# A change to a kernel

A Trainium2 kernel in raw Bass. Each change is traced through the code before it is run; then its result is given, and at the end why.

## The inputs

From the reference program:

~~~python
kernel_name = 'mk_perceiver_d1_seqx_r8_dd0bd0'
~~~

The reference program's inputs, by name, type and shape:

~~~text
x: float32 [32, 64, 128]
ctx_512: float32 [32, 1601, 64]
L0_xattn_ln1_g: float32 [128]
L0_xattn_ln1_b: float32 [128]
L0_xattn_ln2_g: float32 [128]
L0_xattn_ln2_b: float32 [128]
L0_xattn_a1_wq: float32 [16, 128, 32]
L0_xattn_a1_wk: float32 [16, 128, 32]
L0_xattn_a1_wv: float32 [16, 128, 32]
L0_xattn_a1_li1_w: float32 [512, 128]
L0_xattn_a1_li1_b: float32 [128]
L0_xattn_a1_lnx_g: float32 [128]
L0_xattn_a1_lnx_b: float32 [128]
L0_xattn_a1_lny_g: float32 [128]
L0_xattn_a1_lny_b: float32 [128]
L0_xattn_a1_ln3_g: float32 [128]
L0_xattn_a1_ln3_b: float32 [128]
L0_xattn_a1_li2_w: float32 [128, 512]
L0_xattn_a1_li2_b: float32 [512]
L0_xattn_a1_li3_w: float32 [512, 128]
L0_xattn_a1_li3_b: float32 [128]
L0_xattn_a2_wq: float32 [16, 128, 32]
L0_xattn_a2_wk: float32 [16, 64, 32]
L0_xattn_a2_wv: float32 [16, 64, 32]
L0_xattn_a2_li1_w: float32 [512, 128]
L0_xattn_a2_li1_b: float32 [128]
L0_xattn_a2_lnx_g: float32 [128]
L0_xattn_a2_lnx_b: float32 [128]
L0_xattn_a2_lny_g: float32 [64]
L0_xattn_a2_lny_b: float32 [64]
L0_xattn_a2_ln3_g: float32 [128]
L0_xattn_a2_ln3_b: float32 [128]
L0_xattn_a2_li2_w: float32 [128, 512]
L0_xattn_a2_li2_b: float32 [512]
L0_xattn_a2_li3_w: float32 [512, 128]
L0_xattn_a2_li3_b: float32 [128]
L0_attn_Wq: float32 [128, 128]
L0_attn_bq: float32 [128]
L0_attn_Wk1: float32 [128, 128]
L0_attn_bk1: float32 [128]
L0_attn_Wv: float32 [128, 128]
L0_attn_bv: float32 [128]
L0_attn_Wk2: float32 [128, 128]
L0_attn_bk2: float32 [128]
L0_attn_Wp: float32 [128, 128]
L0_attn_bp: float32 [128]
L0_ffn_shared_w1: float32 [256, 128]
L0_ffn_shared_w2: float32 [128, 256]
L0_ffn_expert_w1: float32 [8, 256, 128]
L0_ffn_expert_w2: float32 [8, 128, 256]
L0_ffn_router_w: float32 [8, 128]
L0_ffn_ln_gamma: float32 [128]
L0_ffn_ln_beta: float32 [128]
~~~

## The kernel

This version passes the check below. Parts that the changes do not touch are left out, as marked.

~~~python
from contextlib import ExitStack
import concourse.bass as bass
from concourse import mybir
F32 = mybir.dt.float32
F16 = mybir.dt.float16
ALU = mybir.AluOpType
ACT = mybir.ActivationFunctionType
AX = mybir.AxisListType
P = 128
B, S, C = 32, 64, 128
T, CY = 1601, 64
H, D = 16, 32
TOK = B * S
GROUPS = 4
GB = B // GROUPS
GT = GB * S // P
GN = GB * S
FF = 4 * C
FT = FF // P
HL, DL = 16, 8
NE, FE = 8, 256
NX = NE + 1
# ... lines 23 to 26 left out
TJ = (T + P - 1) // P
# ... lines 28 to 30 left out
EARLY = B - GB
class Chain:
    def __init__(self, eng, sem, base):
        self.eng, self.sem, self.base, self.n = eng, sem, base, 0
    def __call__(self, ins):
        self.n += 1
        ins.then_inc(self.sem, 1)
        self.eng.wait_ge(self.sem, self.base + self.n)
def spread(ap, shape):
    return ap.unsqueeze(len(ap.shape)).broadcast_to(shape)
def perceiver_kernel(nc, a, out):
    with ExitStack() as whole:
        def sb(name, shape, dt=F32, scope=whole):
            return scope.enter_context(nc.sbuf_tensor(name, shape, dt))
        ps = whole.enter_context(nc.psum_tensor("banks", [P, 8, 512], F32))
# ... lines 46 to 48 left out
        w["minus_half"] = sb("minus_half", [P, 16])
# ... lines 50 to 64 left out
        w["value_fold"] = sb("value_fold", [P, H // 2, C])
        w["qkvz"] = sb("qkvz", [P, 4, C])
        w["wp"] = sb("wp", [P, C])
        w["upto"] = sb("upto", [P, P])
        w["before"] = sb("before", [P, P])
        w["prev"] = sb("prev", [P, P])
        w["next"] = sb("next", [P, P])
# ... lines 72 to 74 left out
        w["t2T"] = sb("t2T", [P, 2 * NX, P])
# ... lines 76 to 79 left out
        w["x3"] = sb("x3", [P, TOK // P, C])
# ... lines 81 to 92 left out
        w["attended"] = sb("attended", [P, B, 512])
# ... lines 94 to 98 left out
def prepare_weights(nc, a, w, ps, sb):
    with ExitStack() as ctx:
        sem = lambda n: ctx.enter_context(nc.semaphore("p_" + n))
# ... lines 102 to 122 left out
        dve_steps = sem("dve_steps")
# ... lines 124 to 141 left out
        with nc.Block() as block:
            @block.sync
            def _(sp):
                xv = a["x"].rearrange("(i b) s c -> (b s) i c", b=2)
# ... lines 146 to 209 left out
            def _(pool):
# ... lines 211 to 213 left out
                def keep(name, op, base, pattern, mult, fill=0.0, ap=None):
# ... lines 215 to 220 left out
                    pool.tensor_tensor(rstd[:, k, cols], var[:, k, cols], w["minus_half"][:, 0:GT], ALU.pow).then_inc(rstd_ready, 1)
# ... lines 222 to 254 left out
            def _(dve):
                step = Chain(dve, dve_steps, 0)
                four = lambda t, q: t[:, GT * q:GT * q + GT, :]
                def moments(k, q, src):
# ... lines 259 to 270 left out
                def apply(k, q, src):
# ... lines 272 to 280 left out
                    step(nc.vector.tensor_tensor(four(w["x3"], q), four(n0, q), wide_row(w, "L0_xattn_ln1_b"), ALU.add))
# ... lines 282 to 321 left out
            def _(pe):
# ... lines 323 to 325 left out
                for n, (kind, k) in enumerate(items):
# ... lines 327 to 331 left out
                    if kind == "turn_wide":
                        flat = wide[k][:, :, :].rearrange("p (q r) d -> p q (r d)", q=4)
                        for q in range(4):
                            last = nc.tensor.transpose(four[:, q, :], flat[:, q, :], ident[:, :])
                    elif kind == "turn_narrow":
                        pe.wait_ge(scaled, 2)
                        flat = narrow_g[k][:, :, :].rearrange("p (q r) d -> p q (r d)", q=4)
                        for q in range(4):
                            last = nc.tensor.transpose(bank[:, CY * q:CY * q + CY], flat[:, q, :], ident[0:CY, 0:CY])
                    elif kind == "value_bias":
                        pe.wait_ge(vec_in, vec_n[0])
                        flat = narrow["a2_wv"][:, :, :].rearrange("p (q r) d -> p q (r d)", q=4)
# ... lines 344 to 364 left out
class Norms:
    def __init__(self, nc, sb, var_ready, rstd_ready, per, tag, tiles=GT):
# ... lines 367 to 371 left out
    def moments(self, dve, step, src, twice=False):
# ... lines 373 to 381 left out
    def apply(self, dve, g, k, dst, src):
# ... lines 383 to 390 left out
    def on_pool(self, pool, g, k, minus_half):
        pool.wait_ge(self.var_ready, g * self.per + (k + 1))
        pool.tensor_tensor(self.rstd[:, :], self.var[:, :], minus_half[:, 0:self.tiles], ALU.pow).then_inc(self.rstd_ready, 1)
# ... lines 394 to 396 left out
def latent_self_attention(nc, a, w, ps, sb):
    with ExitStack() as ctx:
        sem = lambda n: ctx.enter_context(nc.semaphore("s_" + n))
        n0 = sb("n0", [P, GT, C])
        xo = sb("xo", [P, GT, C])
        x3 = sb("x3_group", [P, GT, C])
# ... lines 403 to 407 left out
        att = sb("att", [P, 2, H // 4, P])
# ... lines 409 to 413 left out
        hid = sb("hid", [P, FT, GN])
        dve_steps = sem("dve_steps")
# ... lines 416 to 426 left out
        NORMS = 3
        norms = Norms(nc, sb, var_ready, rstd_ready, NORMS, "s")
        pairs = GT
        QUERY, KEY, VALUE, ITEMS = 0, 4, 8, 12
        TURN, SUMS = 7, 6
# ... lines 432 to 451 left out
        def passes(engine, order, walk, between=lambda x: None):
# ... lines 453 to 472 left out
        with nc.Block() as block:
# ... lines 474 to 478 left out
            def _(pool):
                def walk(order, x):
                    for stage, p in order:
                        if stage == "mask":
                            pool.wait_ge(normed, x * pairs + (p + 1))
                            pool.tensor_tensor(prob[:, p, :, :], prob[:, p, :, :],
                                               w["later"][:, :].unsqueeze(1).broadcast_to([P, H, S]), ALU.mult).then_inc(masked, 1)
                        elif stage == "power3":
                            norms.on_pool(pool, x, 0, w["minus_half"])
                        else:
                            norms.on_pool(pool, x - 1, 1 if stage == "power4" else 2, w["minus_half"])
# ... lines 490 to 498 left out
            def _(dve):
                tt = nc.vector.tensor_tensor
                four = lambda b: ps[:, b, :].rearrange("p (i c) -> p i c", i=GT)
                THIS, LATE = 14, 6
                def walk(order, x):
                    y = x - 1
                    step, late = Chain(dve, dve_steps, x * THIS), Chain(dve, late_steps, y * LATE)
# ... lines 506 to 560 left out
            def _(act):
# ... lines 562 to 566 left out
                def walk(order, x):
                    for stage, p in order:
                        if stage == "exp":
                            act.wait_ge(shifted, x * pairs + (p + 1))
                            act.activation(prob[:, p, :, :], prob[:, p, :, :], ACT.Exp, scale=SCORE_SCALE).then_inc(exped, 1)
                        elif stage == "probs":
                            act.wait_ge(probs_turned, x * pairs + (p + 1))
                            if p >= 2:
                                act.wait_ge(summed, x * pairs + (p - 1))
                            act.copy(probT[:, p % 2, :, :], ps[:, HID:HID + 2, :].rearrange("p k (h s) -> p (k h) s", s=P)).then_inc(probT_ready, 1)
                        elif stage == "att":
                            act.wait_ge(summed, x * pairs + (p + 1))
                            if p >= 2:
                                act.wait_ge(attended_pair, x * pairs + (p - 1))
                            act.copy(att[:, p % 2, :, :], ps[:, TURN, :].rearrange("p (k s) -> p k s", s=P)).then_inc(att_ready, 1)
                        elif stage == "features":
                            act.wait_ge(items_filled, (x + 1) * ITEMS)
                            features(x + 1)
                        elif stage == "item":
                            act.wait_ge(items_filled, (x + 1) * ITEMS + (p + 1))
                            for dst, src in item_parts(p)[0]:
                                last = act.copy(dst, src)
                            last.then_inc(items_by_act, 1)
                        elif stage == "turn3":
                            act.wait_ge(n3_turned, x)
                            act.activation(h3T[:, :], ps[:, TURN, :], ACT.Identity, scale=vec("a1_ln3_g"), bias=vec("a1_ln3_b")).then_inc(h3_ready, 1)
                        elif stage == "hid":
                            act.wait_ge(hid_filled, (x - 1) * FT + (p + 1))
                            act.activation(hid[:, p, :], ps[:, HID + p % 2, :], ACT.Gelu, bias=w["li2_b"]["a1"][:, p:p + 1]).then_inc(hid_ready, 1)
                        elif stage == "turnq":
                            act.wait_ge(q_turned, x)
                            act.activation(w["xqT"][:, bass.ds((x - 1) * GN, GN)], ps[:, TURN, :], ACT.Identity, scale=vec("a2_lnx_g"),
                                           bias=vec("a2_lnx_b")).then_inc(q_taken, 1)
# ... lines 600 to 603 left out
            def _(pe):
                ident = w["ident"]
                def turn(src, done):
# ... lines 607 to 609 left out
                def walk(order, x):
                    y = x - 1
                    for stage, p in order:
# ... lines 613 to 643 left out
                        elif stage == "turn_probs":
# ... lines 645 to 647 left out
                            flat = prob[:, p, :, :].rearrange("p (k j) t -> p k (j t)", j=2)
# ... lines 649 to 695 left out
class Context:
    def __init__(self, nc, a, w, sb, sem):
        self.nc, self.a, self.w = nc, a, w
        flat = w["keys"][:, :, :, :, :].rearrange("p q b r t -> p (q b r t)")
        size = TJ * CY
        cut = lambda n, k: flat[:, size * n:size * (n + k)]
# ... lines 702 to 716 left out
        self.dve_steps, self.high_ready = sem("dve_steps"), sem("high_ready")
# ... lines 718 to 736 left out
        pool.tensor_tensor(self.rstd[:, :], self.var[:, :], self.w["minus_half"][:, 0:TJ], ALU.pow).then_inc(self.pool_steps, 1)
# ... lines 738 to 748 left out
        for tiles, high, low in places:
            m = tiles.stop - tiles.start
            pool.tensor_tensor(self.parts[:, high, :], n[:, tiles, :], spread(self.ones[:, tiles], [P, m, CY]), ALU.mult).then_inc(self.high_ready, 1)
        for k, (tiles, high, low) in enumerate(places):
# ... lines 753 to 764 left out
def cross_attention(nc, a, w, ps, sb):
    RING, SCORE, SUM = 4, 0, 7
    HELD = 4
    SUMS_AFTER = {2: (0, 1), 4: (2, 3), 6: (4, 5), 8: (6, 7), 10: (8, 9), 12: (10, 11, 12)}
    with ExitStack() as ctx:
        sem = lambda n: ctx.enter_context(nc.semaphore("c_" + n))
# ... lines 771 to 783 left out
        den_in, den_inv, inv_in = sem("den_in"), sem("den_inv"), sem("inv_in")
# ... lines 785 to 787 left out
        low = room[:, 2 * NX * FE:3 * NX * FE].bitcast(F16)
# ... lines 789 to 795 left out
        turn = [("turn", 0), ("turn", 1)]
# ... lines 797 to 803 left out
        def schedule(i, last):
            ahead1, ahead2 = not (last and i == HB - 1), not (last and i >= HB - 2)
            before, behind = [[] for _ in range(TJ)], [[] for _ in range(TJ)]
# ... lines 807 to 835 left out
        with nc.Block() as block:
# ... lines 837 to 892 left out
            def _(dve):
# ... lines 894 to 962 left out
                def compare(n):
                    tt = nc.vector.tensor_tensor
# ... lines 965 to 991 left out
            def _(act):
                act.sem_inc(exp_done, 2)
                act.sem_inc(sum_out, 1)
                def high(n, base, k, slot):
                    act.wait_ge(ring_filled, base + (n + 1))
                    v = q_hi[:, slot:slot + 2, :].rearrange("p b (h s) -> p h b s", h=H)[:, 4 * k:4 * k + 4, :, :]
                    act.copy(v, ps[:, RING + n % 3, :].rearrange("p (h b s) -> p h b s", h=4, b=2)).then_inc(hi_done, 1)
                def sums_out(x):
                    act.wait_ge(summed, x * TJ + (TJ + HELD))
                    act.copy(w["attended"][:, bass.ds(x, 1), :].rearrange("p o n -> p (o n)"), ps[:, SUM, :]).then_inc(sum_out, 1)
# ... lines 1002 to 1036 left out
            def _(pe):
                pe.sem_inc(summed, HELD)
                def put(ring, item, x, slot):
# ... lines 1040 to 1074 left out
                    if kind == "turn" and item[1] == 1:
# ... lines 1076 to 1078 left out
                for item in first:
                    if item[0] == "turn2":
                        put(ring, ("turn", item[1]), 1, 1)
# ... lines 1082 to 1085 left out
                def put_ahead(ring, item, x, i):
                    n = 2 if item[0] in ("turn", "query") else 1
# ... lines 1088 to 1116 left out
                def one_pass(g, last):
                    ring = Ring(g * ITEMS + FIRST)
                    for i in range(HB):
                        x = g * HB + i
                        pe.wait_ge(rows_in, x * 32 + 32)
                        for j, (early, late) in enumerate(schedule(i, last)):
# ... lines 1123 to 1127 left out
                            for item in late:
                                put_ahead(ring, item, x, i)
                with pe.Fori(0, PASSES - 1) as g:
                    one_pass(g, False)
                one_pass(PASSES - 1, True)
def finish_tokens(nc, a, out, w, ps, sb):
    with ExitStack() as ctx:
        sem = lambda n: ctx.enter_context(nc.semaphore("f_" + n))
        HELD = 4
# ... lines 1137 to 1146 stand in the diff
        hT_parts = sb("hT_parts", [P, 2, GN], F16)
        hid = flat[:, GB * 512:GB * 512 + FT * GN].rearrange("p (f n) -> p f n", f=FT)
        qkvz = flat[:, GB * 512 + FT * GN:].rearrange("p (i k c) -> p i k c", i=GT, k=4)
        q2 = sb("q2", [P, GT, C])
        q2b = sb("q2b", [P, GT, C])
# ... lines 1152 to 1158 stand in the diff
        shifted_l = sb("shifted_l", [P, GT, NE])
        exp_l = sb("exp_l", [P, GT, NE])
        den_l = sb("den_l", [P, GT])
# ... lines 1162 to 1189 stand in the diff
        ov = out.rearrange("(i b) s c -> (b s) i c", b=2)
        vec = lambda n: w["vec"][:, w["vec_of"][n]:w["vec_of"][n] + 1]
        banks4 = lambda b: ps[:, b, :].rearrange("p (i c) -> p i c", i=GT)
        up = lambda *ns: [("up", n) for n in ns]
# ... lines 1194 to 1211 stand in the diff
                for half in range(2):
                    row, place = denominators(w, half, EARLY, B)
                    sp.dma_start(place, row).then_inc(den_in, 16)
                sp.dma_start(x0[:, :, :], xv[:, 0:GT, :]).then_inc(x0_in, 16)
                sp.wait_ge(den_inv, 1)
                for half in range(2):
                    row, place = denominators(w, half, EARLY, B)
                    sp.dma_start(row, place).then_inc(inv_in, 16)
# ... lines 1220 to 1230 stand in the diff
                step = Chain(pool, pool_steps, 0)
                step(pool.memset(both[:, :], 0.0))
# ... lines 1233 to 1264 stand in the diff
                dve.sem_inc(acc_done, 2)
                dve.wait_ge(const_filled, 1)
                i = w["row_of"]["L0_xattn_a2_li1_b"]
                tt(out_bias[:, 0, :], ps[:, SUMS, 0:C], w["row"][:, i, :], ALU.add).then_inc(fold_ready, 1)
                nc.vector.memset(w["value_fold"][0:1, :, :], 0.0).then_inc(fold_ready, 1)
                nc.vector.memset(w["value_fold"][CY:CY + 1, :, :], 0.0).then_inc(fold_ready, 1)
                late = w["den"][:, :, EARLY * 512 // P:]
# ... lines 1272 to 1293 stand in the diff
                            elif n == 2:
                                dve.wait_ge(lin_done, x + 1)
                                step(tt(xo[:, :, :], xo[:, :, :], banks4(SUMS), ALU.add))
                            norms.moments(dve, step, xo, twice=n == 2)
                        elif kind == "apply":
                            norms.apply(dve, x, n, n0, xo).then_inc(norm_ready, 1)
                            if n == 0:
# ... lines 1301 to 1307 stand in the diff
                               w["qkvz_b"][:, :, :].rearrange("p k c -> p (k c)"), ALU.add).then_inc(qkvz_ready, 1)
                        elif kind == "prev":
                            dve.wait_ge(prev_filled, x + 1)
                            step(nc.vector.tensor_scalar(q2b[:, :, :], banks4(TURN), float(DL) ** -0.5, None, ALU.mult))
                            step(nc.vector.tensor_scalar(q2[:, :, :], q2b[:, :, :], 0.02, None, ALU.mult))
                            tt(q2[:, :, :], q2[:, :, :], q2b[:, :, :], ALU.min).then_inc(q2_ready, 1)
                            dve.wait_ge(shifted_up, x + 1)
                            dve.wait_ge(qkvz_ready, x * GT + GT)
                            dve.wait_ge(q2_ready, x + 1)
                        elif kind == "sum":
                            half = arg[1]
                            dve.wait_ge(half_summed, x * 4 * GT + (2 * n + half + 1))
                            q = qkvz[:, n, 0, :] if n < GT else q2[:, n - GT, :]
                            hh = HL // 2
                            four = lambda t: t.rearrange("p (h e d) -> p h e d", e=DL, d=DL)
                            qs = q.rearrange("p (h d) -> p h d", d=DL)[:, hh * half:hh * half + hh, :].unsqueeze(2).broadcast_to([P, hh, DL, DL])
                            tt(four(prods[:, 512 * half:512 * half + 512]), four(ps[:, RING + half, :]), qs, ALU.mult).then_inc(sums_read, 1)
                            if half == 1:
                                dve.wait_ge(sums_read, x * 4 * GT + (2 * n + 2))
                                dst = o1[:, n, :] if n < GT else o2[:, n - GT, :]
                                nc.vector.tensor_reduce(dst, prods.rearrange("p (c d) -> p c d", d=DL), AX.X, ALU.add).then_inc(contracted, 1)
                                dve.wait_ge(contracted, x * 2 * GT + (n + 1))
                                if n < GT:
                                    tt(err[:, n, :], ps[:, SUMS, C * n:C * n + C], o1[:, n, :], ALU.subtract).then_inc(err_ready, 1)
                        elif kind == "y":
                            tt(n0[:, :, :], o1[:, :, :], o2[:, :, :], ALU.add).then_inc(norm_ready, 1)
                            step(tt(xo[:, :, :], xo[:, :, :], wide_row(w, "L0_attn_bp"), ALU.add))
                        elif kind == "low":
# ... lines 1336 to 1378 stand in the diff
                            affine = {0: dict(scale=vec("L0_xattn_a2_ln3_g"), bias=vec("L0_xattn_a2_ln3_b")),
                                      3: dict(scale=vec("L0_ffn_ln_gamma"), bias=vec("L0_ffn_ln_beta"))}.get(n, {})
                            act.activation(hT[:, :] if n == 3 else nT[:, :], ps[:, TURN, :], ACT.Identity, **affine).then_inc(nT_ready, 1)
                            if n == 3:
                                act.wait_ge(nT_ready, x * TURNS + 4)
                                act.copy(hT_parts[:, 0, :], hT[:, :]).then_inc(high_ready, 1)
                        elif kind == "hid":
                            act.wait_ge(hid_filled, x * FT + (n + 1))
                            act.activation(hid[:, n, :], ps[:, RING + n % 2, :], ACT.Gelu, bias=w["li2_b"]["a2"][:, n:n + 1]).then_inc(hid_ready, 1)
                        elif kind == "prev":
# ... lines 1389 to 1395 stand in the diff
                            act.wait_ge(up_filled, y * 2 * NX + (n + 1))
                            if e >= HELD:
                                act.wait_ge(down_filled, y * NX + (e - HELD + 1))
                            act.activation(act1[:, e % HELD, k, :], ps[:, k, :], ACT.Silu, scale=w["s1"][:, n:n + 1]).then_inc(up_ready, 1)
                        elif kind in ("t1", "t2"):
                            each, done = 8 if kind == "t1" else 4, arg[1]
                            m = min(each, 2 * NX - each * n)
                            bank = ps[:, done % 4, :]
# ... lines 1404 to 1413 stand in the diff
                pe.wait_ge(both_ready, 1)
# ... lines 1415 to 1450 stand in the diff
                                                            start=(f == 0), stop=(f == FT - 1))
                            last.then_inc(mlp_done, 1)
                        elif kind == "next":
                            nc.tensor.matmul(ps[:, SUMS, :], w["next"][:, :], n0[:, :, :].rearrange("p i c -> p (i c)"), start=True, stop=True).then_inc(shifted_up, 1)
# ... lines 1455 to 1460 stand in the diff
                                             start=True, stop=True).then_inc(qkvz_filled, 1)
                        elif kind == "prev":
                            pe.wait_ge(qkvz_ready, x * GT + GT)
                            nc.tensor.matmul(ps[:, TURN, :], w["prev"][:, :], qkvz[:, :, 0, :], start=True, stop=True).then_inc(prev_filled, 1)
                        elif kind == "sum":
                            half = arg[1]
                            if half == 0:
                                pe.wait_ge(pairs_ready, x * 2 * GT + (n + 1))
                            if n >= 1:
                                pe.wait_ge(sums_read, x * 4 * GT + (2 * n + half - 1))
                            tri = w["upto"] if n < GT else w["before"]
                            nc.tensor.matmul(ps[:, RING + half, :], tri[:, :], pairs[:, n % 2, 512 * half:512 * half + 512],
                                             start=True, stop=True).then_inc(half_summed, 1)
                        elif kind == "lin":
                            pe.wait_ge(nT_ready, x * TURNS + 3)
                            for i in range(GT):
# ... lines 1477 to 1489 stand in the diff
                            for part in range(2):
                                last = nc.tensor.matmul(ps[:, n % 2, :], w["t1T"][:, n, :], hT_parts[:, part, :], start=(part == 0), stop=(part == 1))
                            last.then_inc(up_filled, 1)
# ... lines 1493 to 1498 stand in the diff
                                                            start=(k == 0), stop=(k == 1))
                            last.then_inc(down_filled, 1)
                        elif kind in ("t1", "t2"):
                            each, done = 8 if kind == "t1" else 4, arg[1]
                            if done >= 4:
                                pe.wait_ge(w_placed, done - 3)
                            bank = ps[:, done % 4, :]
                            for k in range(min(each, 2 * NX - each * n)):
# ... lines 1507 to 1518 stand in the diff
    import concourse.bacc as bacc
# ... lines 1520 to 1530 left out
~~~

## The check

Each version is built for the chip and then run in the instruction-level simulator with its race detector on. The run must end, and the outputs must be finite and agree with the reference within bounds. A version can fail by a data race, a semaphore race, a deadlock, NaN or inf, wrong values, a read of memory that it has not written, or a refusal by the build. The simulator fills memory that was never written with NaN and refuses most reads of bytes that still belong to an earlier tile.

## Change 1, to the kernel above

~~~diff
--- before.py
+++ after.py
@@ -1137,10 +1137,10 @@
         both = sb("both", [P, P])
         out_bias = sb("out_bias", [P, 1, C])
         flat = w["keys"][:, :, :, :, :].rearrange("p q b r t -> p (q b r t)")
-        att = flat[:, 0:GB * 512].rearrange("p (b h s) -> p b h s", b=GB, s=S)
+        spare = flat[:, 0:GB * 512].rearrange("p (b n) -> p b n", b=GB)
         x0 = sb("x0", [P, GT, C])
         added = sb("added", [P, GT, C])
-        xo = sb("xo", [P, GT, C])
+        xo2 = sb("xo2", [P, 2, GT, C])
         n0 = sb("n0", [P, GT, C])
         nT = sb("nT", [P, GN])
         hT = sb("hT", [P, GN])
@@ -1152,7 +1152,6 @@
         err = sb("err", [P, GT, C])
         o1 = sb("o1", [P, GT, C])
         o2 = sb("o2", [P, GT, C])
-        spare = att[:, :, :, :].rearrange("p b h s -> p b (h s)")
         pairs = spare[:, 0:4, :].rearrange("p (u k) n -> p u (k n)", u=2)
         prods = spare[:, 4:6, :].rearrange("p k n -> p (k n)")
         logit_max = sb("logit_max", [P, GT])
@@ -1162,28 +1161,27 @@
         top = sb("top", [P, GT])
         rank = sb("rank", [P, GT, NE])
         best = sb("best", [P, GT])
-        gate = sb("gate", [P, GT, NE])
+        gate2 = sb("gate2", [P, 2, GT, NE])
         act1 = sb("act1", [P, HELD, 2, GN])
         acc = sb("acc", [P, GT, C])
         x0_in, den_in, den_inv, inv_in = sem("x0_in"), sem("den_in"), sem("den_inv"), sem("inv_in")
         dve_steps, pool_steps = sem("dve_steps"), sem("pool_steps")
         both_ready, const_filled, fold_ready = sem("both_ready"), sem("const_filled"), sem("fold_ready")
         var_ready, rstd_ready = sem("var_ready"), sem("rstd_ready")
-        inv_spread, att_out, projected, added_ready = sem("inv_spread"), sem("att_out"), sem("projected"), sem("added_ready")
+        inv_spread, att_out, projected, kept, added_ready = sem("inv_spread"), sem("att_out"), sem("projected"), sem("kept"), sem("added_ready")
         norm_ready, turned, nT_ready = sem("norm_ready"), sem("turned"), sem("nT_ready")
         high_ready, low_ready = sem("high_ready"), sem("low_ready")
         hid_filled, hid_ready, mlp_done = sem("hid_filled"), sem("hid_ready"), sem("mlp_done")
         qkvz_filled, qkvz_ready = sem("qkvz_filled"), sem("qkvz_ready")
         shifted_up, prev_filled, q2_ready, sig_ready = sem("shifted_up"), sem("prev_filled"), sem("q2_ready"), sem("sig_ready")
         pairs_ready, half_summed, sums_read, contracted = sem("pairs_ready"), sem("half_summed"), sem("sums_read"), sem("contracted")
-        err_ready, lin_done = sem("err_ready"), sem("lin_done")
+        err_ready, lin_done, added_read = sem("err_ready"), sem("lin_done"), sem("added_read")
         logits_filled, logits_shifted, logits_exped = sem("logits_filled"), sem("logits_shifted"), sem("logits_exped")
         up_filled, up_ready, down_filled, acc_done, out_stored = (
             sem("up_filled"), sem("up_ready"), sem("down_filled"), sem("acc_done"), sem("out_stored"))
         w_turned, w_placed = sem("w_turned"), sem("w_placed")
         norms = Norms(nc, sb, var_ready, rstd_ready, 3, "f")
         TURNS = 4
-        STEPS = 20
         INV = float(C) ** -0.5
         RING, SUMS, TURN = 4, 6, 7
         xv = a["x"].rearrange("(i b) s c -> (b s) i c", b=2)
@@ -1194,18 +1192,39 @@
         down = lambda e: [("down", e)]
         several = lambda kind, *ns: [(kind, n) for n in range(*ns)]
         halves = lambda *ns: [("sum", n, h) for n in range(*ns) for h in range(2)]
-        BODY = up(0, 1) + several("inv", 0, 4) + down(0) + several("inv", 4, GB) + several("proj", GT)
-        BODY += [("moments", 0)] + up(2, 3, 4, 5) + [("apply", 0)] + down(1) + [("turn", 0)] + up(6)
-        BODY += several("hid", FT) + up(7, 8) + [("mlp",)]
-        BODY += [("moments", 1)] + up(9, 10) + down(2) + [("apply", 1)] + down(3) + [("turn", 1), ("next",)] + several("qkvz", GT) + up(11) + [("prev",)]
-        BODY += halves(0, 1) + up(12) + halves(1, 2) + up(13) + halves(2, 4) + down(4) + halves(4, 6) + up(14) + halves(6, 8) + [("y",)]
-        BODY += up(15) + [("turn", 2)] + up(16) + [("lin",), ("moments", 2)] + up(17) + down(5) + [("apply", 2), ("turn", 3)]
-        BODY += down(6) + [("low",)] + down(7) + down(8) + [("logits",)]
-        before = [s for s in BODY if s[0] not in ("up", "down")]
-        experts = [s for s in BODY if s[0] in ("up", "down")]
         T1 = [("t1", q, q) for q in range(3)]
         T2 = [("t2", q, q + 3) for q in range(5)]
-        opening = [t for pair in zip(before[:8], T1 + T2) for t in pair] + before[8:]
+        OPENING = [t for pair in zip(several("inv", GB), T1 + T2) for t in pair] + several("proj", GT) + [("keep",)]
+        late = lambda e: [("late", e)]
+        BODY = [("moments", 0)] + several("inv", 0, 2) + late(6) + [("apply", 0)] + late(7) + [("turn", 0), ("logits",)] + several("hid", FT) + late(8) + [("mlp",)]
+        BODY += [("moments", 1)] + several("inv", 2, 5) + [("apply", 1)] + several("inv", 5, 6) + [("turn", 1), ("next",)] + several("inv", 6, GB)
+        BODY += several("qkvz", GT) + up(0, 1) + [("prev",)] + up(2, 3)
+        BODY += halves(0, 1) + up(4, 5) + halves(1, 2) + up(6, 7) + halves(2, 3) + down(0) + halves(3, 4) + up(8, 9) + halves(4, 5) + [("proj", 0)]
+        BODY += halves(5, 6) + [("proj", 1)] + halves(6, 7) + [("proj", 2)] + halves(7, 8) + [("y",), ("proj", 3)] + down(1) + [("keep",), ("turn", 2)]
+        BODY += up(10, 11) + [("lin",), ("moments", 2)] + down(2) + up(12, 13) + [("apply", 2)] + down(3) + up(14, 15) + down(4) + up(16, 17)
+        BODY += [("turn", 3), ("low",)] + down(5)
+        TAIL = late(6) + late(7) + [("logits",)] + late(8) + up(0, 1, 2, 3)
+        TAIL += [s for e in range(NX) for s in down(e) + up(*range(2 * e + 4, min(2 * e + 6, 2 * NX)))]
+        EXPERTS = ("up", "down", "logits")
+        AHEAD = ("inv", "proj", "keep")
+        def program():
+            for step in OPENING:
+                yield step[0], 0, None, step[1:]
+            for x in range(GROUPS):
+                for kind, *arg in BODY:
+                    if kind == "late":
+                        if x >= 2:
+                            yield "down", None, x - 2, arg
+                    elif kind in AHEAD:
+                        if x < GROUPS - 1:
+                            yield kind, x + 1, None, arg
+                    elif kind not in EXPERTS or x:
+                        yield kind, x, x - 1, arg
+            for kind, *arg in TAIL:
+                if kind == "late":
+                    yield "down", None, GROUPS - 2, arg
+                else:
+                    yield kind, None, GROUPS - 1, arg
         with nc.Block() as block:
             @block.sync
             def _(sp):
@@ -1220,11 +1239,11 @@
                 def store(y):
                     sp.wait_ge(acc_done, y * NX + (NX + 2))
                     sp.dma_start(ov[:, bass.ds(y * GT, GT), :], acc[:, :, :]).then_inc(out_stored, 16)
-                with sp.Fori(0, GROUPS - 1) as y:
-                    sp.wait_ge(added_ready, y + 1)
-                    sp.dma_start(x0[:, :, :], xv[:, bass.ds((y + 1) * GT, GT), :]).then_inc(x0_in, 16)
+                for y in range(GROUPS):
+                    if y < GROUPS - 1:
+                        sp.wait_ge(added_ready, y + 1)
+                        sp.dma_start(x0[:, :, :], xv[:, (y + 1) * GT:(y + 2) * GT, :]).then_inc(x0_in, 16)
                     store(y)
-                store(GROUPS - 1)
                 sp.wait_ge(out_stored, 16 * GROUPS)
             @block.gpsimd
             def _(pool):
@@ -1233,32 +1252,30 @@
                 step(pool.memset(both[0:1, :], 1.0))
                 pool.memset(both[CY:CY + 1, :], 1.0).then_inc(both_ready, 1)
                 pool.wait_ge(both_ready, 1)
-                def walk(x):
-                    for kind, *arg in before:
-                        if kind == "proj" and arg[0] == 0:
+                for kind, x, y, arg in program():
+                    if kind == "moments":
+                        norms.on_pool(pool, x, arg[0], w["minus_half"])
+                        if arg[0] == 0:
                             pool.wait_ge(x0_in, x * 16 + 16)
-                            pool.tensor_tensor(added[:, :, :], x0[:, :, :], w["x3"][:, bass.ds(x * GT, GT), :], ALU.add).then_inc(added_ready, 1)
-                        elif kind == "moments":
-                            norms.on_pool(pool, x, arg[0], w["minus_half"])
-                        elif kind == "sum" and arg[1] == 0:
-                            n = arg[0]
-                            i = n % GT
-                            if n < GT:
-                                pool.wait_ge(qkvz_ready, x * GT + (i + 1))
-                            else:
-                                pool.wait_ge(err_ready, x * GT + (i + 1))
-                            if n >= 2:
-                                pool.wait_ge(half_summed, x * 4 * GT + (2 * n - 2))
-                            if n == GT:
-                                pool.wait_ge(sig_ready, x + 1)
-                            key = qkvz[:, i, 1 if n < GT else 3, :].rearrange("p (h d) -> p h d", d=DL)
-                            val = (qkvz[:, i, 2, :] if n < GT else err[:, i, :]).rearrange("p (h e) -> p h e", e=DL)
-                            o = pairs[:, n % 2, :].rearrange("p (h e d) -> p h e d", e=DL, d=DL)
-                            pool.tensor_tensor(o, key.unsqueeze(2).broadcast_to([P, HL, DL, DL]), spread(val, [P, HL, DL, DL]),
-                                               ALU.mult).then_inc(pairs_ready, 1)
-                walk(0)
-                with pool.Fori(0, GROUPS - 1) as y:
-                    walk(y + 1)
+                            if x:
+                                pool.wait_ge(added_read, x)
+                            pool.tensor_tensor(added[:, :, :], x0[:, :, :], w["x3"][:, x * GT:x * GT + GT, :], ALU.add).then_inc(added_ready, 1)
+                    elif kind == "sum" and arg[1] == 0:
+                        n = arg[0]
+                        i = n % GT
+                        if n < GT:
+                            pool.wait_ge(qkvz_ready, x * GT + (i + 1))
+                        else:
+                            pool.wait_ge(err_ready, x * GT + (i + 1))
+                        if n >= 2:
+                            pool.wait_ge(half_summed, x * 4 * GT + (2 * n - 2))
+                        if n == GT:
+                            pool.wait_ge(sig_ready, x + 1)
+                        key = qkvz[:, i, 1 if n < GT else 3, :].rearrange("p (h d) -> p h d", d=DL)
+                        val = (qkvz[:, i, 2, :] if n < GT else err[:, i, :]).rearrange("p (h e) -> p h e", e=DL)
+                        o = pairs[:, n % 2, :].rearrange("p (h e d) -> p h e d", e=DL, d=DL)
+                        pool.tensor_tensor(o, key.unsqueeze(2).broadcast_to([P, HL, DL, DL]), spread(val, [P, HL, DL, DL]),
+                                           ALU.mult).then_inc(pairs_ready, 1)
             @block.vector
             def _(dve):
                 tt = nc.vector.tensor_tensor
@@ -1272,22 +1289,25 @@
                 dve.wait_ge(den_in, 32)
                 nc.vector.reciprocal(late, late).then_inc(den_inv, 1)
                 dve.wait_ge(fold_ready, 3)
-                def walk(schedule, x, y=None):
-                    step = Chain(dve, dve_steps, x * STEPS)
-                    for kind, *arg in schedule:
+                def walk():
+                    step = Chain(dve, dve_steps, 0)
+                    for kind, x, y, arg in program():
                         n = arg[0] if arg else None
+                        xo = xo2[:, (y if kind in EXPERTS else x) % 2, :, :]
                         if kind == "inv":
                             dve.wait_ge(inv_spread, x * GB + (n + 1))
-                            tt(att[:, n, :, :].rearrange("p h s -> p (h s)"), w["attended"][:, bass.ds(x * GB + n, 1), :].rearrange("p o n -> p (o n)"),
-                               ps[:, RING + n % 2, :], ALU.mult).then_inc(att_out, 1)
+                            att = w["attended"][:, x * GB + n, :]
+                            tt(att, att, ps[:, RING + n % 2, :], ALU.mult).then_inc(att_out, 1)
                         elif kind == "proj" and n == 0:
-                            if schedule is BODY:
-                                dve.wait_ge(acc_done, y * NX + 3)
-                            step(tt(xo[:, :, :], w["x3"][:, bass.ds(x * GT, GT), :], out_bias[:, :, :].broadcast_to([P, GT, C]), ALU.add))
+                            if x >= 2:
+                                dve.wait_ge(acc_done, (x - 2) * NX + 3)
+                            step(tt(xo[:, :, :], w["x3"][:, x * GT:x * GT + GT, :], out_bias[:, :, :].broadcast_to([P, GT, C]), ALU.add))
+                        elif kind == "keep":
+                            dve.wait_ge(projected, x * GT + GT)
+                            tt(xo[:, :, :], xo[:, :, :], banks4(TURN), ALU.add).then_inc(kept, 1)
                         elif kind == "moments":
                             if n == 0:
-                                dve.wait_ge(projected, x * GT + GT)
-                                step(tt(xo[:, :, :], xo[:, :, :], banks4(SUMS), ALU.add))
+                                dve.wait_ge(kept, x + 1)
                             elif n == 1:
                                 dve.wait_ge(mlp_done, x + 1)
                                 step(tt(xo[:, :, :], xo[:, :, :], banks4(SUMS), ALU.add))
@@ -1301,7 +1321,8 @@
                                 dve.wait_ge(norm_ready, x * TURNS + 1)
                                 step(tt(xo[:, :, :], xo[:, :, :], wide_row(w, "L0_xattn_a2_li3_b"), ALU.add))
                                 dve.wait_ge(added_ready, x + 1)
-                                step(tt(xo[:, :, :], xo[:, :, :], added[:, :, :], ALU.add))
+                                tt(xo[:, :, :], xo[:, :, :], added[:, :, :], ALU.add).then_inc(added_read, 1)
+                                dve.wait_ge(added_read, x + 1)
                         elif kind == "qkvz":
                             dve.wait_ge(qkvz_filled, x * GT + (n + 1))
                             tt(qkvz[:, n, :, :].rearrange("p k c -> p (k c)"), ps[:, RING + n % 2, :],
@@ -1336,43 +1357,36 @@
                             dve.wait_ge(high_ready, x + 1)
                             tt(hT_parts[:, 1, :], hT[:, :], hT_parts[:, 0, :], ALU.subtract).then_inc(low_ready, 1)
                         elif kind == "logits":
-                            dve.wait_ge(logits_filled, x + 1)
+                            dve.wait_ge(logits_filled, y + 1)
                             logits = ps[:, SUMS, 0:GT * NE].rearrange("p (i e) -> p i e", i=GT)
                             step(nc.vector.tensor_reduce(logit_max[:, :], logits, AX.X, ALU.max))
                             tt(shifted_l[:, :, :], logits, spread(logit_max[:, :], [P, GT, NE]), ALU.subtract).then_inc(logits_shifted, 1)
-                            dve.wait_ge(logits_shifted, x + 1)
+                            dve.wait_ge(logits_shifted, y + 1)
                             step(nc.vector.tensor_scalar(rank[:, :, :], shifted_l[:, :, :], 0.0, None, ALU.is_equal))
                             step(tt(rank[:, :, :], rank[:, :, :], w["iota_down"][:, :].unsqueeze(1).broadcast_to([P, GT, NE]), ALU.mult))
                             step(nc.vector.tensor_reduce(best[:, :], rank[:, :, :], AX.X, ALU.max))
                             step(tt(rank[:, :, :], rank[:, :, :], spread(best[:, :], [P, GT, NE]), ALU.is_equal))
-                            dve.wait_ge(logits_exped, x + 1)
+                            dve.wait_ge(logits_exped, y + 1)
                             step(nc.vector.tensor_reduce(den_l[:, :], exp_l[:, :, :], AX.X, ALU.add))
                             step(nc.vector.reciprocal(top[:, :], den_l[:, :]))
-                            step(tt(gate[:, :, :], rank[:, :, :], spread(top[:, :], [P, GT, NE]), ALU.mult))
+                            step(tt(gate2[:, y % 2, :, :], rank[:, :, :], spread(top[:, :], [P, GT, NE]), ALU.mult))
                         elif kind == "down":
                             dve.wait_ge(down_filled, y * NX + (n + 1))
                             if n == 0:
+                                if y:
+                                    dve.wait_ge(out_stored, y * 16)
                                 tt(acc[:, :, :], xo[:, :, :], banks4(2), ALU.add).then_inc(acc_done, 1)
                             else:
                                 dve.wait_ge(acc_done, y * NX + (n + 2))
                                 for i in range(GT):
                                     last = nc.vector.scalar_tensor_tensor(out=acc[:, i, :], in0=ps[:, 2 + n % 2, C * i:C * i + C],
-                                                                          scalar=gate[:, i, n - 1:n], in1=acc[:, i, :], op0=ALU.mult, op1=ALU.add)
+                                                                          scalar=gate2[:, y % 2, i, n - 1:n], in1=acc[:, i, :], op0=ALU.mult, op1=ALU.add)
                                 last.then_inc(acc_done, 1)
-                    if schedule is not experts:
-                        assert step.n == STEPS, step.n
-                    if schedule is BODY:
-                        dve.wait_ge(out_stored, y * 16 + 16)
-                    elif schedule is before:
-                        dve.wait_ge(dve_steps, x * STEPS + STEPS)
-                walk(before, 0)
-                with dve.Fori(0, GROUPS - 1) as y:
-                    walk(BODY, y + 1, y)
-                walk(experts, 0, GROUPS - 1)
+                walk()
             @block.scalar
             def _(act):
-                def walk(schedule, x, y=None):
-                    for kind, *arg in schedule:
+                def walk():
+                    for kind, x, y, arg in program():
                         n = arg[0] if arg else None
                         if kind == "turn":
                             act.wait_ge(turned, x * TURNS + (n + 1))
@@ -1389,7 +1403,7 @@
                             act.wait_ge(qkvz_ready, x * GT + GT)
                             act.activation(qkvz[:, :, 3, :], qkvz[:, :, 3, :], ACT.Sigmoid, scale=0.02 * INV).then_inc(sig_ready, 1)
                         elif kind == "logits":
-                            act.wait_ge(logits_shifted, x + 1)
+                            act.wait_ge(logits_shifted, y + 1)
                             act.activation(exp_l[:, :, :], shifted_l[:, :, :], ACT.Exp).then_inc(logits_exped, 1)
                         elif kind == "up":
                             e, k = n // 2, n % 2
@@ -1404,10 +1418,7 @@
                             act.wait_ge(w_turned, done + 1)
                             act.copy(w[kind + "T"][:, each * n:each * n + m, :],
                                      (bank.bitcast(F16) if kind == "t1" else bank)[:, 0:P * m].rearrange("p (k c) -> p k c", c=P)).then_inc(w_placed, 1)
-                walk(opening, 0)
-                with act.Fori(0, GROUPS - 1) as y:
-                    walk(BODY, y + 1, y)
-                walk(experts, 0, GROUPS - 1)
+                walk()
             @block.tensor
             def _(pe):
                 ident = w["ident"]
@@ -1415,36 +1426,46 @@
                 for k in range(H // 2):
                     last = nc.tensor.matmul(ps[:, SUMS, 0:C], both[:, :], w["value_fold"][:, k, :], start=(k == 0), stop=(k == H // 2 - 1))
                 last.then_inc(const_filled, 1)
-                def walk(schedule, x, y=None):
-                    for kind, *arg in schedule:
+                def walk():
+                    for kind, x, y, arg in program():
                         n = arg[0] if arg else None
                         if kind == "inv":
+                            if x == GROUPS - 1 and n == 0:
+                                pe.wait_ge(inv_in, 32)
                             if n >= 2:
                                 pe.wait_ge(att_out, x * GB + (n - 1))
                             nc.tensor.matmul(ps[:, RING + n % 2, :], w["sel"][:, :, :].rearrange("p u c -> p (u c)"),
-                                             w["attended"][:, bass.ds(x * GB + n, 1), :].rearrange("p o n -> p (o n)"), start=True, stop=True).then_inc(inv_spread, 1)
+                                             w["attended"][:, x * GB + n, :], start=True, stop=True).then_inc(inv_spread, 1)
                         elif kind == "proj":
-                            if isinstance(x, int) and n == 0:
+                            if x == 0 and n == 0:
                                 pe.wait_ge(fold_ready, 3)
+                            elif n == 0:
+                                pe.wait_ge(q2_ready, x)
                             pe.wait_ge(att_out, x * GB + (2 * n + 2))
                             for k in range(H // 2):
                                 for u in range(2):
-                                    last = nc.tensor.matmul(ps[S * u:S * u + S, SUMS, C * n:C * n + C], att[:, 2 * n + u, k, :], w["value_fold"][:, k, :],
+                                    last = nc.tensor.matmul(ps[S * u:S * u + S, TURN, C * n:C * n + C], w["attended"][:, x * GB + 2 * n + u, S * k:S * k + S], w["value_fold"][:, k, :],
                                                             start=(k == 0), stop=(k == H // 2 - 1))
                             last.then_inc(projected, 1)
                         elif kind == "turn":
                             pe.wait_ge(norm_ready, x * TURNS + (n + 1))
+                            if n == 2:
+                                pe.wait_ge(kept, min(x + 2, GROUPS))
                             for i in range(GT):
                                 last = nc.tensor.transpose(ps[:, TURN, P * i:P * i + P], n0[:, i, :], ident[:, :])
                             last.then_inc(turned, 1)
                         elif kind == "hid":
                             if n == 0:
                                 pe.wait_ge(nT_ready, x * TURNS + 1)
+                                if x < GROUPS - 1:
+                                    pe.wait_ge(att_out, (x + 1) * GB + 2)
                             if n >= 2:
                                 pe.wait_ge(hid_ready, x * FT + (n - 1))
                             nc.tensor.matmul(ps[:, RING + n % 2, :], w["li2"]["a2"][:, P * n:P * n + P], nT[:, :], start=True, stop=True).then_inc(hid_filled, 1)
                         elif kind == "mlp":
                             pe.wait_ge(hid_ready, x * FT + FT)
+                            if x:
+                                pe.wait_ge(logits_shifted, x)
                             for i in range(GT):
                                 for f in range(FT):
                                     last = nc.tensor.matmul(ps[:, SUMS, C * i:C * i + C], hid[:, f, P * i:P * i + P], w["li3"]["a2"][:, f, :],
@@ -1455,6 +1476,7 @@
                         elif kind == "qkvz":
                             if n == 0:
                                 pe.wait_ge(nT_ready, x * TURNS + 2)
+                                pe.wait_ge(att_out, min(x + 2, GROUPS) * GB)
                             if n >= 2:
                                 pe.wait_ge(qkvz_ready, x * GT + (n - 1))
                             nc.tensor.matmul(ps[:, RING + n % 2, :], nT[:, P * n:P * n + P], w["qkvz"][:, :, :].rearrange("p k c -> p (k c)"),
@@ -1477,13 +1499,15 @@
                                 last = nc.tensor.matmul(ps[:, SUMS, C * i:C * i + C], nT[:, P * i:P * i + P], w["wp"][:, :], start=True, stop=True)
                             last.then_inc(lin_done, 1)
                         elif kind == "logits":
-                            pe.wait_ge(nT_ready, x * TURNS + 4)
+                            pe.wait_ge(nT_ready, y * TURNS + 4)
                             for i in range(GT):
                                 last = nc.tensor.matmul(ps[:, SUMS, NE * i:NE * i + NE], hT[:, P * i:P * i + P], w["router"][:, :], start=True, stop=True)
                             last.then_inc(logits_filled, 1)
                         elif kind == "up":
                             if n >= 2:
                                 pe.wait_ge(up_ready, y * 2 * NX + (n - 1))
+                            if n == 0 and y == 0:
+                                pe.wait_ge(w_placed, 8)
                             if n == 0:
                                 pe.wait_ge(high_ready, y + 1)
                                 pe.wait_ge(low_ready, y + 1)
@@ -1493,6 +1517,8 @@
                         elif kind == "down":
                             pe.wait_ge(up_ready, y * 2 * NX + (2 * n + 2))
                             pe.wait_ge(acc_done, y * NX + (n + 1))
+                            if y == 0 and n == 0:
+                                pe.wait_ge(w_placed, 8)
                             for i in range(GT):
                                 for k in range(2):
                                     last = nc.tensor.matmul(ps[:, 2 + n % 2, C * i:C * i + C], act1[:, n % HELD, k, P * i:P * i + P], w["t2T"][:, 2 * n + k, :],
@@ -1507,12 +1533,7 @@
                                 last = nc.tensor.transpose((bank.bitcast(F16) if kind == "t1" else bank)[:, P * k:P * k + P], w[kind + "T"][:, each * n + k, :],
                                                            w["ident16"][:, :] if kind == "t1" else ident[:, :])
                             last.then_inc(w_turned, 1)
-                walk(opening, 0)
-                pe.wait_ge(w_placed, 8)
-                pe.wait_ge(inv_in, 32)
-                with pe.Fori(0, GROUPS - 1) as y:
-                    walk(BODY, y + 1, y)
-                walk(experts, 0, GROUPS - 1)
+                walk()
 _OUT = ((B, S, C), "float32")
 def kernel(**inputs):
     import numpy as np
~~~

### Trace

1. Diff in order.
 - Buffers: `att` in `w["keys"]` becomes `spare` (same bytes). `xo` becomes `xo2[P,2,GT,C]`, and `gate` becomes `gate2[P,2,GT,NE]`.
 - Semaphores `kept` and `added_read` are new. STEPS is gone.
 - Schedule: OPENING, BODY, TAIL and `program()`; "inv", "proj" and "keep" run one group ahead. "late" downs 6, 7 and 8 run for group x-2.
 - sync: the loop is unrolled, with load of x0 (but for the last trip) and then `store(y)` in each trip.
 - Pool: `added` moves to moments 0 and waits for `added_read`.
 - DVE: in-place multiply into `w["attended"]`, the keep stage (bank 7), acc guarded by `out_stored`, and per-parity gate.
 - ACT: one walk, with logits indexed by y.
 - PE: proj writes bank TURN (7); new waits on `q2_ready`, `kept`, `att_out` and `logits_shifted`; those on `inv_in` and `w_placed` move into the walk.

2. program() by hand. The opening yields inv 0..7 with t1/t2, proj 0..3 and keep, all x=0. Body 0 has no experts and no late. Body 1 has experts with y=0: logits, up 0..17, down 0..5. Body 2 has late 6, 7, 8 for y=0, then logits, up and down 0..5 for y=1. Body 3 does the same for y=1 and y=2. TAIL has late 6, 7, 8 for y=2 and everything for y=3. Each (kind, group, n) appears once, so the counting thresholds are complete.

3. PSUM bank 7. Does proj of group x+1 overwrite the prev product before DVE has read it? `pe.wait_ge(q2_ready, x)`, with x the ahead group, demands the q2 of the current body, and that follows the last read of TURN. Before turn 2, `pe.wait_ge(kept, min(x + 2, GROUPS))` is 2 in body 0 (opening plus one) and 4 in bodies 2 and 3. That orders the transpose behind the keep read.

4. Bank 6. logits y=x-1 lands between turn 0 and mlp. `pe.wait_ge(logits_shifted, x)` means both DVE reads of the logits are over, since DVE's step wait puts the reduce before the subtract that signals. Before the logits write, lin's sum was read ahead of apply 2 and turn 3, which `nT_ready >= y*4+4` covers.

5. Banks 4 and 5. In body 0, inv 0 and 1 for x=1 follow opening inv 6 and 7, whose reads are covered by proj 3 waiting `att_out >= 8`. hid 0 waits `att_out >= 10`. inv 2 comes after mlp, which waited for all hid_ready. qkvz 0 waits `att_out >= 16`. Ordered.

6. Parity of `xo2`. proj 0 for x=2 (in body 1) writes slot 0, which down 0 of y=0 reads. `dve.wait_ge(acc_done, (x - 2) * NX + 3)` is 3: the base of 2 plus down 0, placed just before in the same body. No stall, and the slot is free. `gate2`: late 8 of y=0 in body 2 follows logits of y=1, which writes slot 1 while slot 0 is read. Distinct.

7. act1 ring of 4. In body 1, up 16 needs `down_filled >= 5`, and down 4 precedes it. up 14 needs 4, and down 3 precedes it. PE down n needs `acc_done >= 9y+n+1`: down 6 of y=0 needs 7, and the value after downs 0..5 is 8. These waits are met.

8. `hT_parts`: ACT rewrites it at turn 3, after PE's turn 3 transposes, which follow up 17 in PE order. PE matmuls complete in program order by the Trainium skill's TensorE page, so `turned` covers those reads.

9. Store and load. The sync queue runs:
 - start: load x0 group 0, x0_in = 16.
 - y=0: wait `added_ready >= 1`, load group 1, x0_in = 32; then store(0): `sp.wait_ge(acc_done, y * NX + (NX + 2))` = 11.
 - y=1: wait `added_ready >= 2`, load group 2, x0_in = 48; then store(1).
 So the load of group 2 stands behind acc_done = 11. When does acc_done reach 11? It starts at `dve.sem_inc(acc_done, 2)`, and each down adds 1. Body 1 gives six downs, so 8. The remaining three are late 6, 7 and 8, all in body 2, giving 9, 10 and 11.

10. Does body 2 need group 2's x0 before late 8? Pool at moments 0, x=2: `pool.wait_ge(x0_in, x * 16 + 16)` = 48, then the add that raises added_ready to 3. DVE order in body 2 is moments 0, inv 0, inv 1, late 6, apply 0, late 7, logits, late 8. In apply with n == 0 stands `dve.wait_ge(added_ready, x + 1)` = 3. At that point late 6 has left acc_done at 9.

11. The cycle: DVE in apply 0 waits for added_ready 3; Pool waits for x0_in 48; sync must first pass store(0), which waits for acc_done 11; the two missing increments are DVE's own late 7 and late 8, behind its wait. Could another instruction increment any of these? `added_ready` is raised only by the Pool add, x0_in only by the sync loads, and acc_done only by the sem_inc and the downs, in the printed lines. Nothing else breaks it.

12. Does an earlier group hit the same thing? Body 1 needs x0_in 32, issued before store(0), and added_ready 1 comes in body 0. It runs. In the passing version all nine downs of y lay in body y+1, so store(y) freed sync before body y+2; moving downs 6..8 to body y+2 closed the loop. `added_read` is no obstacle: Pool at x=2 wants 2, which body 1 delivers.

13. In-place attended: DVE waits for `inv_spread` after PE's read, so the overwrite is ordered. The denominator DMAs concern rows EARLY onward, and PE waits for `inv_in >= 32` before inv 0 of x=3. Operands of the new lines are SBUF fp32 or one PSUM input, as the engines allow. `denominators` and the `w["sel"]` build are left out and not judged.

14. Weighing: no race or unwritten read was found in the opening or in bodies 0 and 1. The cycle in body 2 is certain on every schedule, as it rests on in-order queues and exact counts. The forecast is a hang at group 2, with DVE, Pool and sync waiting on each other.

Verdict before the run: it deadlocks (chance of passing: 3 in 100).

### Result

The version deadlocked.

~~~text
DeadlockException: Deadlock detected!
simulate(): machine quiescent with 26 timeline(s) still parked — deadlock:
  core 0 I-6928: parked on SemWait { wait: SyncWait { sync_type: semaphore, id: 219, ant_name: Some("f_acc_done"), wait_mode: sem_ge_imm, wait_value: Some(11), wait_reg: None }, receive_overhead_ns: 0 }
  core 0 I-7014: parked on SemWait { wait: SyncWait { sync_type: semaphore, id: 176, ant_name: Some("f_x0_in"), wait_mode: sem_ge_imm, wait_value: Some(48), wait_reg: None }, receive_overhead_ns: 8 }
  core 0 I-7515: parked on SemWait { wait: SyncWait { sync_type: semaphore, id: 191, ant_name: Some("f_added_ready"), wait_mode: sem_ge_imm, wait_value: Some(3), wait_reg: None }, receive_overhead_ns: 7 }
  core 0 I-8131: parked on SemWait { wait: SyncWait { sync_type: semaphore, id: 214, ant_name: Some("f_logits_shifted"), wait_mode: sem_ge_imm, wait_value: Some(2), wait_reg: None }, receive_overhead_ns: 8 }
[cut]
~~~

## Trying a fix

Steps 9 to 11 found it: I-6928 is sync's store(0) wait for `f_acc_done` 11, I-7014 Pool's for `f_x0_in` 48, I-7515 DVE's for `f_added_ready` 3. ACT's `f_logits_shifted` 2 follows. The message is cut. Each x0 load must precede the store two groups back.

~~~diff
--- before.py
+++ after.py
@@ -1240,8 +1240,11 @@
                     sp.wait_ge(acc_done, y * NX + (NX + 2))
                     sp.dma_start(ov[:, bass.ds(y * GT, GT), :], acc[:, :, :]).then_inc(out_stored, 16)
+                def load(x):
+                    sp.wait_ge(added_ready, x)
+                    sp.dma_start(x0[:, :, :], xv[:, x * GT:(x + 1) * GT, :]).then_inc(x0_in, 16)
+                load(1)
                 for y in range(GROUPS):
-                    if y < GROUPS - 1:
-                        sp.wait_ge(added_ready, y + 1)
-                        sp.dma_start(x0[:, :, :], xv[:, (y + 1) * GT:(y + 2) * GT, :]).then_inc(x0_in, 16)
+                    if y + 2 < GROUPS:
+                        load(y + 2)
                     store(y)
                 sp.wait_ge(out_stored, 16 * GROUPS)
~~~

Sync now runs load 1, load 2, store 0, load 3, store 1, store 2, store 3. Load 2 needs only `added_ready` 2 from body 1, so Pool gets 48 before late 8 is due. Load 3 needs 3 and follows store 0, whose 11 comes in body 2. Each load still follows Pool's read of `x0`. Bodies 2, 3 and TAIL now run for the first time and could show a hidden race, but their printed counts and bank waits hold. Chance of passing: 86 in 100.

The patched version failed with a data race.

~~~text
PsumBankConflict: PSUM bank conflict (core 0): PE WRITE(banks) and the earlier DVE READ(banks) both use PSUM bank 2, partitions 0-31, and nothing orders them: the earlier instruction is DVE instruction #2157 and engine PE is only synchronized with DVE instructions through #2146. Two engines may not access one 2048-byte PSUM bank within the same 32-partition quadrant at the same time, reads included and whether or not their bytes overlap (here partitions 0-127 on DVE and 0-127 on PE): the bank is one single-ported RAM per partition and the hardware does not arbitrate. On trn2 the NEFF runs to completion and NRT reports TRAINIUM_NC_ERROR_TYPE_PSUM_COLLISION (NRT_EXEC_COMPLETED_WITH_ERR, code 1004), a colliding read can return corrupted data and a colliding Activation or DVE write is mostly dropped; measured for every pairing of a PE write, an Activation read or write and a DVE read or write in one block, clean across quadrants and across banks. Order the two with a semaphore wait, or put them on different banks. (neuron-cc's scheduler fences such pairs, in a pass concourse does not run
~~~

### A second try, on top of the first

The first fault is gone: no deadlock is reported, and a race it hid now shows. PE writes `banks` bank 2 while DVE #2157 may read it; PE knows DVE only through #2146. Even downs use bank 2, so down 0 follows down 8 of the group before. PE's `pe.wait_ge(acc_done, y * NX + (n + 1))` gives 28 for y=3, n=0, but `acc_done` starts at 2: 28 means 26 downs, through down 7 of y=2. Down 8 makes it 29. In bodies 2 and 3, apply 1 and turn 1 lie between; the changed TAIL puts only up 0 to 3 there, so it likely made this pair. Down 0 must wait for 9y + 2. Down 1 already does, and up 0 is behind late 8's `up_ready`. The wait itself is the right place, since it then holds under any schedule.

~~~diff
--- before.py
+++ after.py
@@ -1520,5 +1520,5 @@
                         elif kind == "down":
                             pe.wait_ge(up_ready, y * 2 * NX + (2 * n + 2))
-                            pe.wait_ge(acc_done, y * NX + (n + 1))
+                            pe.wait_ge(acc_done, y * NX + max(n + 1, 2))
                             if y == 0 and n == 0:
                                 pe.wait_ge(w_placed, 8)
~~~

Down 0 of y=3 now waits for 29, raised by DVE's last read in down 8 of y=2, so bank 2 is free. For y=0 the wait is 2, met by the initial `sem_inc`. Down 8 of the earlier group precedes down 0 in both PE and DVE order and needs nothing from it, so no cycle arises. The rest of TAIL keeps its counts. A further hidden race in the last group is the remaining risk. Chance of passing: 88 in 100.

The patched version passed the check.

The run confirms both edits together: the check passes, though the patched version was not run on a chip. They cure both faults and keep the change's overlap. Reordering `logits` behind `late(8)` in TAIL would mend the second too, untested. The first try's "Bodies 2, 3 and TAIL now run for the first time" is false of body 2, which the first run had entered; its "bank waits hold" fell with the race.

## Why change 1 failed

The deciding rule comes from the code: exact counts on in-order queues whose waits block what follows. Before the change all nine downs of y stood in body y + 1, so `store(y)` finished before the next body needed its load.

The second rule, from the Trainium skill's "PSUM — Partial Sum Buffer", is that PE and DVE may not access one bank and quadrant at once. PE's write must therefore be ordered behind the last reader of the bank in the group before, by its own threshold or by a chain of other waits. Nine downs per group is odd, so down 8 and the next down 0 both use bank 2, and 9y + 1 leaves down 8 out; in TAIL no other wait made up for it.

Before the change, `logits` followed `down(8)` in BODY. For the down 0 after the loop, ACT's `logits` at the end of the last trip waited for DVE's `logits_shifted`, signalled behind that read, and only then did ACT run up 0 and 1, whose `up_ready` PE's down 0 awaits. In the loop, inv 2's `att_out` wait ordered it too. The changed TAIL puts `logits` ahead of `late(8)` and loses that.

The cycle uses no simulator peculiarity, so a chip would hang too; not run.

The trace in hindsight. The forecast was right. Steps 9 to 11 decided it, and they hold. Step 2 lists the logits of body 2 after late 8, but they stand between late 7 and late 8, as step 10 has it. The result settles whether anything else raises `acc_done`, `x0_in` or `added_ready` in time: nothing did.

Step 7 checked the `acc_done` thresholds only for progress, not for reuse of bank 2 between groups. The deadlock hid that race, and the first try's run showed it once the cycle was gone; the patched version passed. Step 14 claimed no race only for the opening and bodies 0 and 1, so it is not contradicted. Step 13 set `denominators` and `w["sel"]` aside as left out, and the verdict did not rest on them.

To carry over. When the last steps of one group are moved into a later group's body, recount every queue that waits for those steps and check that it does not also hold, further back, a load or other step which that later body needs first. Check too that the first step of the next group is still ordered, directly or through other waits, after the last reader of the bank that it reuses, in the tail as in the body.
